# A change to a kernel

A Trainium2 kernel in raw Bass. Each change is traced through the code before it is run; then its result is given, and at the end why.

## The inputs

From the reference program:

~~~python
kernel_name = 'mk_vit_tower_d2_tok_img768_r4_172b73'
~~~

The reference program's inputs, by name, type and shape:

~~~text
x: float32 [128, 3, 64, 64]
L0_tok_ln_gamma: float32 [3840]
L0_tok_ln_beta: float32 [3840]
L0_tok_W: float32 [192, 3840]
L0_tok_b: float32 [192]
L0_attn_w_qkv: float32 [576, 192]
L0_attn_b_qkv: float32 [576]
L0_attn_w_proj: float32 [192, 192]
L0_attn_b_proj: float32 [192]
L0_ffn_gate_w: float32 [192, 4]
L0_ffn_gate_b: float32 [4]
L0_ffn_gate_center: float32 [4]
L0_ffn_w1: float32 [4, 192, 768]
L0_ffn_b1: float32 [4, 768]
L0_ffn_w2: float32 [4, 768, 192]
L0_ffn_b2: float32 [4, 192]
L1_attn_w_key: float32 [512, 192]
L1_attn_w_value: float32 [512, 192]
L1_attn_w_query: float32 [512, 192]
L1_attn_w_gate: float32 [8, 192]
L1_attn_w_out: float32 [192, 512]
L1_ffn_w_fc: float32 [192, 6144]
L1_ffn_w_proj: float32 [6144, 192]
L1_ffn_w_gate: float32 [192, 8]
~~~

## The kernel

This version passes the check below. Parts that the changes do not touch are left out, as marked.

~~~python
from contextlib import ExitStack
import concourse.bass as bass
from concourse import mybir
F32 = mybir.dt.float32
BF16 = mybir.dt.bfloat16
I32 = mybir.dt.int32
I16 = mybir.dt.int16
U32 = mybir.dt.uint32
ALU = mybir.AluOpType
ACT = mybir.ActivationFunctionType
AX = mybir.AxisListType
IMGS, CH, SIDE = 128, 3, 64
PATCH = 16
GRID = SIDE // PATCH
NTOK = GRID * GRID
TOKS = IMGS * NTOK
DIM = 192
# ... lines 18 to 21 left out
HEADS, HD = 12, 16
K1 = DIM - 128
# ... lines 24 to 27 left out
E0, E1 = 4, 8
HID = 768
HCH = HID // 128
# ... lines 31 to 46 left out
TOK_ROWS = (0, 3, 1, 2)
SUM_AT = {"y0": 0, "y3": 6, "m2": 2, "y1": 4, "y2": 0}
TURN_AT = {0: 6, 3: 6, 1: 4, 2: 0}
# ... lines 50 to 60 left out
def build(nc, x_strips, x_blocks, tok_w, tok_w_un, tok_gb, tok_b, consts, qkv_w, qkv_b, proj_w, proj_b,
          gate0_w, gate0_b, ffn0_a, ffn0_b, ffn0_2, ffn0_b2, lin_q, lin_kT, lin_vT, lin_oT, lin_gT,
          gate1_w, ffn1_a, ffn1_b, ffn1_2, rows0, rows1, made0, made1, out):
    with ExitStack() as ctx:
        def sb(name, shape, dt=F32):
            return ctx.enter_context(nc.sbuf_tensor(name, shape, dt))
        sems = {}
        def sem(name):
            if name not in sems:
                sems[name] = ctx.enter_context(nc.semaphore(name))
            return sems[name]
# ... lines 72 to 74 left out
        xT0 = sb("xT0", [128, TOKS])
        xT1 = sb("xT1", [128, TOKS])
        arena = sb("arena", [128, 33024])
        stat = sb("stat", [128, 512])
        def view(off, shape, dt=F32, parts=slice(0, 128)):
# ... lines 80 to 123 left out
        wpT0 = sb("wpT0", [128, DIM], BF16)
        wpT1 = sb("wpT1", [K1 + 3, DIM], BF16)
# ... lines 126 to 129 left out
        pbc = sb("pbc", [128, 2, DIM])
# ... lines 131 to 133 left out
        F0 = dict(n=0, E=E0, sel=1, tiles=TILES0, rows=K1 + 1, w1a=ffn0_a, w1b=ffn0_b, w2=view(f0_at, [E0 * HCH * DIM]),
# ... lines 135 to 140 left out
        b1_all = sb("b1_all", [128, E0 * HCH])
        gate_w0 = [sb("gate0_w0", [128, E0]), sb("gate1_w0", [128, E1])]
        gate_w1 = [sb("gate0_w1", [128, E0]), sb("gate1_w1", [128, E1])]
# ... lines 144 to 161 left out
        wqn = view(at, [4, DIM]); at += 4 * DIM
# ... lines 163 to 169 left out
        wgx0 = view(at, [8, 16]); at += 128
        wgx1 = view(at, [8, 16]); at += 128
        k0bd = view(at, [4, 32]); at += 128
# ... lines 173 to 176 left out
        PT = view(at, [TOKS]); at += TOKS
        ltmp = view(at, [64]); at += 64
        first0 = view(at, [NTOK]); at += NTOK
        first1 = view(at, [NTOK]); at += NTOK
# ... lines 181 to 199 left out
        def one_hot(F):
            cols = 16 * F["E"] * F["sel"]
# ... lines 202 to 207 left out
        S = view(12288, [16, HEADS * 16]); S_odd = view(18432, [16, HEADS * 16])
        v_sb = view(15360, [16, DIM])
        dist = view(21504, [3072], BF16)
        nq = view(23040, [3072], I16)
        rsum, rmin, rmax = view(24576, [192]), view(24768, [192]), stat[:, 288:480]
        Ee = S.rearrange("p a b -> p (a b)")
# ... lines 214 to 221 left out
        ps = ctx.enter_context(nc.psum_tensor("ps", [128, 8, 512], F32))
        def o_of(tq):
            return half_ps[tq // 2][:, 4 * DIM * (tq % 2):4 * DIM * (tq % 2) + 4 * DIM]
        def turned_to(dst, tq):
            return dst[:, 512 * tq:512 * tq + 512].rearrange("p (t j c) -> p j t c", t=4, j=4)
        def turned_from(src):
            return src.rearrange("p (j t c) -> p j t c", t=4, j=4)
        def o1_of(tq):
            return o1[:, 4 * tq:4 * tq + 4, :].rearrange("p j (h d) -> p h j d", h=HEADS)
# ... lines 231 to 236 left out
        def of_row(x, i):
            return x.rearrange("p (b t) -> p b t", t=NTOK)[:, :, 4 * i:4 * i + 4]
        def of_keys(kk, which, i):
            return kk.rearrange("p x (s a t) -> p x s a t", s=4, a=2)[:, :, which, :, 4 * i:4 * i + 4]
        def of_pairs(ap, odd):
            return ap.rearrange("p (x o a t) -> p x o a t", o=2, a=2, t=ap.shape[1] // IMGS)[:, :, odd]
        def turn_bank(stage, i):
            return 2 * (i % 2) + (2 if stage == 3 else 0)
        def xT1_half(stage, i):
            r = 64 * (i % 2) if stage == 2 else 0
            return xT1[r:r + K1, 512 * i:512 * i + 512]
        def lin_ps(t):
            return ps[:, (6, 7, 0)[t // 2 % 3], DIM * (t % 2):DIM * (t % 2) + DIM]
        def gate_ps(n):
            at = 432 + 16 * n
# ... lines 252 to 258 stand in the diff
        def _(sp):
            def weights_in(b):
                if inner(b):
                    sp.dma_start(w_un[:, 3 * b:3 * b + 3, :], tok_w_un[:, 3 * b:3 * b + 3, :]).then_inc(sem(f"w_in{b}"), 16)
# ... lines 263 to 285 left out
            for tile, part, row, n in QKV_TILES:
                sp.dma_start(wnat[part:part + n, tile, :], qkv_w[row:row + n, :]).then_inc(sem("wnat_in"), 16)
                col = 128 * tile + part
                sp.dma_start(wT1[K1:K1 + 1, col:col + n], qkv_b[:, row:row + n]).then_inc(sem("bias_in"), 16)
# ... lines 290 to 294 left out
            sp.dma_start(gate_w0[0][:], gate0_w[0:128, :]).then_inc(sem("gate_in"), 16)
            sp.dma_start(gate_w1[0][0:K1], gate0_w[128:DIM, :]).then_inc(sem("gate_in"), 16)
            sp.dma_start(gate_b[:], gate0_w[DIM:DIM + 1, :].to_broadcast([128, E0])).then_inc(sem("gate_in"), 16)
            sp.dma_start(gate_c[:], gate0_b.to_broadcast([128, E0])).then_inc(sem("gate_in"), 16)
            sp.dma_start(gate_w0[1][:], gate1_w[0:128, :]).then_inc(sem("gate_in"), 16)
            sp.dma_start(gate_w1[1][0:K1], gate1_w[128:DIM, :]).then_inc(sem("gate_in"), 16)
            def rows_out(F):
                for i in range(4):
                    sp.wait_ge(sem("xn_act"), 4 * (1 + F["n"]) + i + 1)
                    sp.dma_start(F["src"].rearrange("(b t) c -> b t c", t=NTOK)[:, 4 * i:4 * i + 4, :],
# ... lines 305 to 326 left out
            sp.dma_start(F0["w2"], ffn0_2).then_inc(sem("ffn_in0"), 16)
            sp.dma_start(b2_all, ffn0_b2.to_broadcast([128, E0 * DIM])).then_inc(sem("b2_in"), 16)
# ... lines 329 to 345 left out
        def _(pool):
            steps = [0]
            def link(ins):
                steps[0] += 1
                ins.then_inc(sem("pool_step"), 1)
                pool.wait_ge(sem("pool_step"), steps[0])
            pool.memset(xT1[K1:128, :], 1.0).then_inc(sem("ones_row"), 1)
# ... lines 353 to 399 left out
        def _(act):
            steps = [0]
            def link(ins):
                steps[0] += 1
                ins.then_inc(sem("act_step"), 1)
                act.wait_ge(sem("act_step"), steps[0])
# ... lines 406 to 454 left out
            def transposed(stage):
                for i in range(4):
                    bank = turn_bank(stage, i)
                    act.wait_ge(sem("xT_ps"), 4 * stage + i + 1)
                    act.activation(xT0[:, 512 * i:512 * i + 512], ps[:, bank, :], ACT.Copy).then_inc(sem("xT0_ready"), 1)
                    act.activation(xT1_half(stage, i), ps[0:K1, bank + 1, :], ACT.Copy).then_inc(sem("xT1_ready"), 1)
            def queries(g, mt):
# ... lines 462 to 467 left out
                elif mt == 1:
                    for x in range(4):
                        ins = act.activation(of_keys(kk0, x, i), src.rearrange("p (x a t) -> p x a t", a=2, t=4), ACT.Copy,
                                             scale=key_mask[x])
# ... lines 472 to 475 left out
            def values(start, end):
                for n in range(12 + start, 12 + end):
                    act.wait_ge(sem("qkv_ps"), n + 1)
                    act.activation(v_sb[:, 2 * (n - 12):2 * (n - 12) + 2, :],
                                   ps[:, V_BANKS[n - 12], 0:2 * DIM].rearrange("p (a b) -> p a b", a=2),
                                   ACT.Copy, scale=0.5).then_inc(sem("v_act"), 1)
            def scores(g):
                act.wait_ge(sem("s_ps"), g + 1)
                src = ps[:, 4 * (g % 2):4 * (g % 2) + 3, :].rearrange("p r (a t c) -> p a t r c", a=2, t=4)
                for odd, (dst, mask) in enumerate(((S, mask_a), (S_odd, mask_b))):
                    ins = act.activation(dst[:, 4 * g:4 * g + 4, :].rearrange("p t (r c) -> p t r c", r=3), src[:, odd], ACT.Copy, scale=mask)
# ... lines 487 to 494 left out
            turned(3)
            for g in (2, 3):
                for mt in QK_PARTS[g]:
# ... lines 498 to 504 stand in the diff
                    act.activation(wrow[:, c, x, :], ones[0:96, :], ACT.Copy, scale=stat[0:96, col:col + 1])
            act.wait_ge(sem("gate_in"), 96)
            for n in range(2):
                act.activation(gate_neg[n][0][:], gate_w0[n][:], ACT.Copy, scale=-1 / DIM)
                ins = act.activation(gate_neg[n][1][:], gate_w1[n][0:K1], ACT.Copy, scale=-1 / DIM)
            ins.then_inc(sem("wproj_ready"), 1)
# ... lines 511 to 519 stand in the diff
                b = part_of[part][1]
                act.activation(vbd[:, b, j, :], v_rows[:, b], ACT.Copy, scale=stat[:, 244 + j:245 + j]).then_inc(sem("v_act"), 1)
            def powers(part):
                act.wait_ge(sem("q_ready"), part + 1)
                act.activation(half_ps[part].bitcast(I32), nq[:, part_of[part][0]], ACT.Copy,
                               scale=8388608.0, bias=157.0 * 8388608.0).then_inc(sem("power_ready"), 1)
            def squares(part):
                c = part_of[part][0]
                act.wait_ge(sem("r_ready"), part + 2)
                act.activation(Ee[:, c], dist[:, c], ACT.Square, scale=-1.0, bias=stat[:, 506:507]).then_inc(sem("power_ready"), 1)
            def guess(part):
                act.wait_ge(sem("exp_int"), part + 1)
                link(act.activation(half_ps[part], Ee[:, part_of[part][0]], ACT.Ln, scale=2.0 ** -30))
                act.activation(half_ps[part], half_ps[part], ACT.Exp, scale=-1.0).then_inc(sem("guess"), 1)
            def thirds(part):
                act.wait_ge(sem("ratio"), part + 1)
# ... lines 536 to 541 stand in the diff
            act.wait_ge(sem("v_act"), 8)
            powers(1)
            squares(1)
            guess(0)
# ... lines 546 to 554 left out
            act.wait_ge(sem("wp_ps"), 1)
            for n in range(2):
                g0, g1 = gate_ps(n)
                act.activation(gate_w0[n][:], g0, ACT.Copy)
                ins = act.activation(gate_w1[n][0:K1], g1, ACT.Copy)
            ins.then_inc(sem("gate_out"), 1)
            act.wait_ge(sem("o_read"), 1)
            act.activation(o_first, half_ps[0], ACT.Copy).then_inc(sem("o_copied"), 1)
            act.wait_ge(sem("scalars"), 2)
            for tq in range(2, 4):
                ins = act.activation(o1_of(tq), o_of(tq).rearrange("p (h j d) -> p h j d", h=HEADS, j=4), ACT.Identity,
                                     bias=stat[:, 10:11], scale=stat[:, 504:505])
            link(ins)
            act.activation(aq[:, 8:16].rearrange("p a b -> p (a b)"), o1[:, 8:16].rearrange("p a b -> p (a b)"), ACT.Relu,
                           bias=stat[:, 505:506]).then_inc(sem("aq_act"), 1)
            for tq in range(4):
                act.wait_ge(sem("aqT_ps"), tq + 1)
                act.activation(turned_to(aqT1[0:K1], tq), turned_from(ps[0:K1, 6 + tq % 2, :].bitcast(BF16)[:, 0:512]),
                               ACT.Copy).then_inc(sem("aq_act"), 1)
            act.wait_ge(sem("scalars"), 3)
            half = pp[:, 8:16].rearrange("p a b -> p (a b)")
            link(act.activation(half, half, ACT.Identity, bias=stat[:, 10:11], scale=stat[:, 7:8]))
            link(act.activation(half, half, ACT.Relu, bias=stat[:, 14:15], scale=-1.0))
            act.activation(half, half, ACT.Identity, bias=stat[:, 9:10], scale=-1.0).then_inc(sem("pp_act"), 1)
            def hot_rows(F):
                hot = in_tile(F)
                act.wait_ge(sem("hot"), F["n"] + 1)
                act.activation(hot[:, :, 1, :], hot[:, :, 0, :], ACT.Copy, scale=cst[:, C_P:C_P + 1]).then_inc(sem("hot_rows"), 1)
            def gelus(F):
                n, N = F["n"], F["tiles"]
                def tile(k, u):
                    at_least(act, sem(f"b_ps{n}"), k - 1)
                    if n == 0:
                        e = act.value_load(te_i[0:1, 3, bass.ds(k, 1)], min_val=0, max_val=(E0 - 1) * HCH)
                    act.wait_ge(sem(f"a_ps{n}"), 2 * k + 2)
                    for half in range(2):
                        if n == 0:
                            for c in range(3 * half, 3 * half + 3):
                                ins = act.activation(hT[:, u % 2, 128 * c:128 * c + 128], ps[:, up_bank(u, half), 128 * (c % 3):128 * (c % 3) + 128],
                                                     ACT.Gelu, bias=b1_all[:, bass.ds(e + c, 1)])
# ... lines 595 to 608 left out
            hot_rows(F0)
            gelus(F0)
            transposed(2)
            act.wait_ge(sem("near_xn"), 6)
            for t in range(NTOK // 2):
                ins = act.activation(h[:, t, :], h[:, t, :], ACT.Identity, bias=stat[:, 480 + t:481 + t], scale=stat[:, 448 + t:449 + t])
            ins.then_inc(sem("h_plus"), 1)
            act.wait_ge(sem("lin_ab"), 1)
            def blocks(rws, bank):
                return ps[rws, bank, :].rearrange("p (c s) -> p c s", c=4)[:, :, 0:32]
# ... lines 619 to 623 left out
            act.activation(stat[:, 501:502], stat[:, 500:501], ACT.Exp, scale=-1.0).then_inc(sem("gate_exp"), 1)
# ... lines 625 to 632 left out
        def _(pe):
            def keep_clock(count, bank=7):
                for _ in range(count):
                    pe.transpose(ps[:, bank, 0:128], ones, ident)
            def transposes(i):
                pe.wait_ge(sem("xn_ready"), i + 1)
                pe.wait_ge(sem("xn_act"), i + 1)
                row = TOK_ROWS[i]
                bank = TURN_AT[row]
# ... lines 642 to 644 left out
                for j in range(4):
                    pe.transpose(ps[:, bank, 128 * j:128 * j + 128], xn[:, 4 * row + j, 0:128], ident)
                for j in range(4):
                    mm = pe.transpose(ps[0:K1, bank + 1, 128 * j:128 * j + 128], xn[:, 4 * row + j, 128:DIM], ident)
                mm.then_inc(sem("xT_ps"), 1)
            def turn_rows(stage, i, ready):
                pe.wait_ge(sem("h_row"), ready)
                if i >= 2:
                    pe.wait_ge(sem("xT0_ready"), 4 * stage + i - 1)
                    pe.wait_ge(sem("xT1_ready"), 4 * stage + i - 1)
                bank = turn_bank(stage, i)
                for j in range(4):
                    pe.transpose(ps[:, bank, 128 * j:128 * j + 128], h[:, 4 * i + j, 0:128], ident)
                for j in range(4):
                    mm = pe.transpose(ps[0:K1, bank + 1, 128 * j:128 * j + 128], h[:, 4 * i + j, 128:DIM], ident)
                mm.then_inc(sem("xT_ps"), 1)
            def logits(F, i):
                n = F["n"]
                if i == 0:
# ... lines 664 to 674 stand in the diff
                pe.wait_ge(sem("mm_ready"), n + 1)
                pe.transpose(ps[0:2, turn_bank, 384:512], stat[:, 0:2], ident).then_inc(sem("mmT_ps"), 1)
                pe.wait_ge(sem("mm_diag"), n + 1)
                pe.matmul(ps[:, bank, 384:386], ones[0:2, :], stat[0:2, 4:6], start=True, stop=True).then_inc(sem("mm_ps"), 1)
# ... lines 679 to 682 left out
            def part(name, j, strip, rows, w, b, c):
                left[name, j] -= 1
                mm = pe.matmul(sum_ps(name, j), xs[rows, strip, 2 * j + b, 128 * c:128 * c + 128], w[rows],
                               start=(name, j // 2) not in opened, stop=left[name, j] == 0, skip_group_check=True)
                opened.add((name, j // 2))
                return mm
# ... lines 689 to 702 left out
            def turned_weights(c, kw):
                for t in range(5):
                    nr = 128 if t < 4 else 64
                    o = ps[0:kw.stop - kw.start, 6 - 4 * c + t // 4, 128 * (t % 4):128 * (t % 4) + nr]
                    mm = pe.transpose(o, wnat[0:nr, t, kw], ident[0:nr, 0:nr])
                return mm
            for n, (name, strip, P) in enumerate((("y0", 1, 1), ("y3", 3, 0), ("m2", 2, 2), ("y1", 1, 0), ("y2", 3, 1))):
# ... lines 710 to 717 left out
                for b in COLS:
# ... lines 719 to 737 left out
                    for c, j in columns(b):
                        w = w_row[:, 3 * (b + 1) + c, :] if P == 2 else w_of(P, b, c)
                        mm = part(name, j, strip, slice(0, 128), w, b, c)
                mm.then_inc(sem("tok_ps"), 1)
# ... lines 742 to 761 left out
            def values(start, end):
                for n in range(start, end):
                    if n in (3, 6):
                        pe.wait_ge(sem("v_act"), n // 3)
                    if n >= 2:
                        pe.wait_ge(sem("s_act"), 3 if n < 4 else 4)
                    for u in range(2):
                        cols = slice(128 * (2 * n + u), 128 * (2 * n + u) + 128)
                        o = ps[:, V_BANKS[n], DIM * u:DIM * u + DIM]
                        pe.matmul(o, xT0[:, cols], wT0[:, 384:576], start=True, stop=False)
                        mm = pe.matmul(o, xT1[0:K1 + 1, cols], wT1[:, 384:576], start=False, stop=True)
                    mm.then_inc(sem("qkv_ps"), 1)
            def scores(g):
# ... lines 775 to 778 left out
                for tl in range(4):
                    for j in range(4):
                        col = 128 * (4 * g + tl) + 32 * j
                        low, high, own = slice(0, 64), slice(64, 128), slice(64 * (j % 2), 64 * (j % 2) + 64)
                        for r, (rows, q, k) in enumerate(((low, q0, kk0[:, col // 32]), (high, q0, kk0[:, col // 32]), (own, q1, kk1[:, col // 64]))):
                            o = ps[32 * j:32 * j + 32, 4 * (g % 2) + r, :].rearrange("p (a t s m) -> p a t s m", a=2, t=4, s=4)[:, :, tl]
                            mm = pe.matmul(o.rearrange("p a s m -> p s a m"), q[rows, col:col + 32],
                                           k[rows].rearrange("p (s a m) -> p s a m", s=4, a=2), start=True, stop=True, skip_group_check=True)
                mm.then_inc(sem("s_ps"), 1)
# ... lines 788 to 795 left out
            values(0, 3)
            spread(0, 0, 1)
            values(3, 8)
            pe.wait_ge(sem("wproj_ready"), 1)
            pe.wait_ge(sem("s_dve"), 4)
            pe.wait_ge(sem("v_act"), 8)
# ... lines 802 to 809 left out
            for n in range(2):
                for x, (o, rows, w) in enumerate(zip(gate_ps(n), (128, K1), (gate_w0[n], gate_w1[n]))):
                    pe.matmul(o, ident[0:rows, 0:rows], w[0:rows], start=True, stop=False, skip_group_check=True)
                    pe.matmul(o, ones[:, 0:rows], gate_neg[n][0][:], start=False, stop=False, skip_group_check=True)
                    pe.matmul(o, ones[0:K1, 0:rows], gate_neg[n][1][:], start=False, stop=True, skip_group_check=True)
            pe.transpose(ps[:, 4, 400:400 + E0 * HCH], b1_rows[:], ident[0:E0 * HCH, 0:E0 * HCH]).then_inc(sem("wp_ps"), 1)
            pe.wait_ge(sem("v_act"), 8)
            for tq in range(4):
                pe.wait_ge(sem("wTr_ready"), tq + 1)
                pe.wait_ge(sem("v_act"), 12 if tq < 2 else 16)
                o = o_of(tq)
                for hd in range(HEADS):
                    for tt in range(4):
                        T = 4 * tq + tt
                        mm = pe.matmul(o[32 * tt:32 * tt + 32, 64 * hd:64 * hd + 64], wTr[:, T * HEADS + hd, :],
                                       vbd[:, T * HEADS + hd].rearrange("p j d -> p (j d)"), start=True, stop=True, skip_group_check=True)
                mm.then_inc(sem("o_ps"), 1)
# ... lines 827 to 834 stand in the diff
                    pe.wait_ge(sem("aq_act"), tq)
                for j in range(4):
                    mm = pe.transpose(psb[6 + tq % 2][0:K1, 128 * j:128 * j + 128], aq[:, 4 * tq + j, 128:DIM], identb)
                mm.then_inc(sem("aqT_ps"), 1)
# ... lines 839 to 845 stand in the diff
                o = ps[:, t // 2, DIM * (t % 2):DIM * (t % 2) + DIM]
                pe.matmul(o, a0[:, :, t], wpT0[:], start=True, stop=False)
                mm = pe.matmul(o, a1[:, :, t], wpT1[:], start=False, stop=True)
                if t % 2:
                    mm.then_inc(sem("p_ps"), 1)
            spread(2, 6, 7)
            def router(F):
                n, E = F["n"], F["E"]
                pe.wait_ge(sem("chosen"), n + 1)
                cols = E * 16 * F["sel"]
                pe.matmul(ps[:, 6, 0:cols], ones_bf[:], one_hot(F), start=True, stop=True)
                pe.matmul(ps[:, 5, 0:cols], below_bf[:], one_hot(F), start=True, stop=True).then_inc(sem("rank_ps"), 1)
                pe.wait_ge(sem("hot"), n + 1)
                pe.wait_ge(sem("hot_rows"), n + 1)
                for c in range(16 * F["sel"]):
                    if c % 4 == 0:
                        pe.wait_ge(sem("placed"), 4 * n + c // 4 + 1)
                    mm = pe.matmul(ps[:, 7, 0:2 * F["tiles"]], place[:, c, :], in_tile(F)[:, c].rearrange("p a k -> p (a k)"),
                                   start=(c == 0), stop=(c == 16 * F["sel"] - 1))
                mm.then_inc(sem("inverse_ps"), 1)
            def experts(F):
                n, N, rows = F["n"], F["tiles"], F["rows"]
# ... lines 868 to 872 left out
                def up(k, u, j):
# ... lines 874 to 876 left out
                    for c in range(HCH):
                        pe.matmul(ps[:, up_bank(u, c // 3), 128 * (c % 3):128 * (c % 3) + 128], w_up[:, u, 128 * c:128 * c + 128],
                                  sT[:, u, 0:128], start=(c % 3 == 0), stop=False, skip_group_check=True)
                def rest(u):
                    for c in range(3):
                        cols = slice(128 * c, 128 * c + 128)
                        w = w_up[:, u, HID + 128 * c:HID + 128 * c + 128]
                        m0 = pe.matmul(ps[:, up_bank(u, 0), cols], w[0:64], sT[0:64, u, 128:256], start=False, stop=True,
                                       skip_group_check=True)
                        m1 = pe.matmul(ps[:, up_bank(u, 1), cols], w[64:128], sT[64:128, u, 128:256], start=False, stop=True,
                                       skip_group_check=True)
                    m0.then_inc(sem(f"a_ps{n}"), 1)
                    m1.then_inc(sem(f"a_ps{n}"), 1)
                def expert_of(k):
                    return pe.value_load(te_i[0:1, 1, bass.ds(k, 1)], min_val=0, max_val=(F["E"] - 1) * HCH * DIM)
                def down(k, u, e2):
# ... lines 893 to 895 left out
                    for c in range(HCH):
                        mm = pe.matmul(ps[:, result_bank(k, N), 0:DIM], hT[:, u % 2, 128 * c:128 * c + 128], F["w2"][:, bass.ds(e2 + DIM * c, DIM)],
                                       start=(c == 0), stop=(c == HCH - 1))
                    mm.then_inc(sem(f"b_ps{n}"), 1)
# ... lines 900 to 928 left out
                pe.wait_ge(sem(f"ffn_in{n}"), 16 if n == 0 else 16 * E1 // 2)
                triples_of(pe, N, step)
                if N % 3:
                    down(N - 1, (N - 1) % 6, expert_of(N - 1))
            pe.wait_ge(sem("scalars"), 3)
            keep_clock(18)
# ... lines 935 to 943 stand in the diff
            experts(F0)
            last = TILES0 - 1
            pe.wait_ge(sem(f"y_st0{last % 3}"), 16 * (last // 3 + 1))
            keep_clock(16)
            for i in range(4):
                turn_rows(2, i, 3 + i)
# ... lines 950 to 953 left out
            pe.wait_ge(sem("xT1_ready"), 12)
            pe.wait_ge(sem("lin_in"), 128)
            pe.wait_ge(sem("lin_set"), 1)
# ... lines 957 to 974 stand in the diff
                mm = pe.matmul(ps[32 * c:32 * c + 32, 7, 0:DIM], v0bd[:, c, :], woT[:, c, :], start=True, stop=True)
            mm.then_inc(sem("lin_ab"), 1)
            pe.wait_ge(sem("lin_a"), 1)
            for half in range(2):
                for n in range(2):
                    tb = 2 * half + n
                    pe.matmul(ps[:, 2 + tb, :], A0, xT0[:, 512 * tb:512 * tb + 512], start=True, stop=False)
                for n in range(2):
                    tb, rws = 2 * half + n, slice(64 * n, 64 * n + 64)
                    pe.matmul(ps[:, 2 + tb, :], A1[rws], xT1[rws, 512 * tb:512 * tb + 512], start=False,
                              stop=True).then_inc(sem("lin_s"), 1)
            def out_products(i):
                pe.wait_ge(sem("lin_p"), i + 1)
                for t in range(4 * i, 4 * i + 4):
                    if t >= 6 and t % 2 == 0:
                        pe.wait_ge(sem("h_row"), 6 + t // 2 - 2)
                    mm = pe.matmul(lin_ps(t), PT[:, 128 * t:128 * t + 128], Bo, start=True, stop=True)
                    if t % 2:
                        mm.then_inc(sem("lin_o"), 1)
            out_products(0)
            out_products(1)
            turn_rows(3, 0, 8)
# ... lines 997 to 1007 stand in the diff
            experts(F1)
        @block.vector
        def _(dve):
            steps = [0]
            def link(ins):
                steps[0] += 1
                ins.then_inc(sem("dve_step"), 1)
                dve.wait_ge(sem("dve_step"), steps[0])
# ... lines 1016 to 1022 left out
            def layer_norm(i):
# ... lines 1024 to 1037 left out
                for j in range(2):
                    ins = dve.tensor_scalar(xn[:, 4 * i + j, :], h[:, 4 * i + j, :], mv[:, j, 0:1], y[:, j:j + 1],
                                            ALU.subtract, ALU.mult)
                ins.then_inc(sem("xn_ready"), 1)
            st = stat[:, 288:384].rearrange("p (a b) -> p a b", a=NTOK)
# ... lines 1043 to 1046 left out
            def layer_norms(ins):
                mv = stat[:, 384:416].rearrange("p (a b) -> p a b", a=NTOK)
# ... lines 1049 to 1051 left out
                for t in range(NTOK):
# ... lines 1053 to 1059 left out
            for n, (P, b) in enumerate(TRIPLES):
# ... lines 1061 to 1063 left out
                rows = slice(64, 128) if P == 0 else slice(0, 64)
# ... lines 1065 to 1160 left out
            def less(n, strip):
                dve.wait_ge(sem("tok_ps"), n + 1)
                dve.wait_ge(sem("x_in2"), 16)
                for odd in (1, 0):
                    dve.tensor_tensor(xs[:, strip, odd::2], xs[:, strip, odd::2], xs[:, 2, odd::2],
                                      ALU.subtract).then_inc(sem("x_less"), 1)
# ... lines 1167 to 1205 left out
            dve.tensor_copy(of_row(xT1[0:K1], i), ps[0:K1, TURN_AT[i] + 1, :].rearrange("p (j b) -> p b j", j=4)
# ... lines 1207 to 1210 left out
            dve.tensor_tensor(gate_b[:], gate_b[:], gate_c[:], ALU.subtract)
# ... lines 1212 to 1219 left out
            dve.tensor_tensor(stat[:, 264:268], stat[:, 248:252], stat[:, 249:253], ALU.subtract)
            projection_rows()
            def scores(g):
# ... lines 1223 to 1227 left out
                dve.wait_ge(sem("s_dve"), g + 1)
                ins = dve.tensor_reduce(rmax[:, 48 * g:48 * g + 48], S[:, 4 * g:4 * g + 4, :].rearrange("p t (s m) -> p (t s) m", m=16),
                                        AX.X, ALU.max)
                if g == 3:
# ... lines 1232 to 1241 stand in the diff
                dve.wait_ge(sem("mm_ps"), n + 1)
                link(dve.tensor_copy(stat[:, 12:14], ps[:, bank, 384:386]))
                link(dve.tensor_tensor(stat[:, 6:7], stat[:, 12:13], stat[:, 13:14], ALU.add))
                link(dve.tensor_scalar(stat[:, 6:7], stat[:, 6:7], 1 / 15, FQ_EPS, ALU.mult, ALU.max))
                link(dve.reciprocal(stat[:, 7:8], stat[:, 6:7]))
                link(dve.tensor_scalar(stat[:, 8:9], stat[:, 13:14], stat[:, 7:8], ROUND, ALU.mult, ALU.add))
                if n < 2:
                    dve.tensor_scalar(ninv, stat[:, 7:8], -1.0, None, ALU.mult)
                    dve.tensor_scalar(stat[:, 505:506], stat[:, 8:9], -1.0, 15.0, ALU.mult, ALU.add).then_inc(sem("scalars"), 1)
                else:
                    link(dve.tensor_scalar(stat[:, 9:10], stat[:, 8:9], -1.0, ROUND + 15, ALU.mult, ALU.add))
                    dve.tensor_scalar(stat[:, 14:15], stat[:, 9:10], ROUND, None, ALU.add).then_inc(sem("scalars"), 1)
                dve.wait_ge(sem("scalars"), n + 1)
# ... lines 1255 to 1260 stand in the diff
            link(dve.tensor_tensor(stat[:, 284:285], scale, scale, ALU.mult))
            link(dve.reciprocal(stat[:, 285:286], stat[:, 284:285]))
            link(dve.tensor_scalar(raw[:, 2:3], stat[:, 285:286], 1.0 / 0.35815147, None, ALU.mult))
            link(dve.tensor_scalar(fl, raw, ROUND, ROUND, ALU.add, ALU.subtract))
            link(dve.tensor_tensor(gt, fl, raw, ALU.is_gt))
            link(dve.tensor_tensor(fl, fl, gt, ALU.subtract))
# ... lines 1267 to 1273 left out
            link(dve.tensor_tensor(k_sq, stat[:, 508:509], k_sq, ALU.subtract))
# ... lines 1275 to 1277 left out
            def rows(ap):
                return ap.rearrange("p (a b) -> p a b", b=16)
            part_of = [(slice(1536 * x, 1536 * x + 1536), slice(96 * x, 96 * x + 96)) for x in range(2)]
            def across(ap, part):
                return ap[:, part_of[part][1]].unsqueeze(2).to_broadcast([128, 96, 16])
# ... lines 1283 to 1289 stand in the diff
            def exponentials(part):
                c, b = part_of[part]
                dve.wait_ge(sem("power_ready"), 2 * part + 2)
                dve.scalar_tensor_tensor(Ee[:, c], Ee[:, c], k_sq, half_ps[part], ALU.add, ALU.mult).then_inc(sem("exp_int"), 1)
                dve.wait_ge(sem("exp_int"), part + 1)
                link(dve.tensor_reduce(rsum[:, b], rows(Ee[:, c]), AX.X, ALU.add))
            def ratios(part):
                R = Ee[:, part_of[part][0]]
                dve.wait_ge(sem("guess"), part + 1)
                link(dve.scalar_tensor_tensor(R, R, 2.0 ** -30, half_ps[part], ALU.mult, ALU.mult))
                link(dve.scalar_tensor_tensor(R, R, 2.0, half_ps[part], ALU.subtract, ALU.mult))
                dve.scalar_tensor_tensor(rows(R.bitcast(I32)), rows(R), -2.0 ** -30, across(rsum, part), ALU.mult,
                                         ALU.mult).then_inc(sem("ratio"), 1)
            def weights(part):
                R = rows(Ee[:, part_of[part][0]])
# ... lines 1305 to 1311 left out
                for tq in range(2):
                    quarter = slice(48 * tq, 48 * tq + 48)
                    at = 96 * part + 48 * tq
# ... lines 1315 to 1323 stand in the diff
            exponentials(0)
            exponentials(1)
            ratios(0)
# ... lines 1327 to 1329 left out
            for part in range(2):
                dve.wait_ge(sem("o_ps"), 2 * part + 2)
                dve.tensor_reduce(stat[:, 240 + part:241 + part], half_ps[part], AX.X, ALU.max)
# ... lines 1333 to 1364 stand in the diff
                                               pbc[:, 0:1, :].to_broadcast([128, 2, DIM]), 1.0, -3e38, ALU.mult, ALU.max,
                                               stat[:, 232 + b:233 + b])
                if b in (4, 7):
# ... lines 1368 to 1371 left out
            level_scalars(2, stat[:, 232:240], 2, 6, 7)
            for c in range(2):
                half = flat(pp[:, 8 * c:8 * c + 8])
                if c == 0:
                    link(dve.tensor_scalar(half, half, inv, ROUND, ALU.mult, ALU.add))
                    link(dve.tensor_scalar(half, half, stat[:, 14:15], ROUND, ALU.min, ALU.subtract))
# ... lines 1378 to 1380 left out
                dve.scalar_tensor_tensor(hs, half, scale, hs, ALU.mult, ALU.add).then_inc(sem("h_row"), 1)
                dve.wait_ge(sem("h_row"), c + 1)
                ins = ln_stats(4 * c, 4 + 12 * c)
            def choose(oh, p, most, ge, idx, E):
                iota = cst[:, C_IOTA:C_IOTA + E].unsqueeze(1).to_broadcast([128, NTOK, E])
                link(dve.tensor_reduce(most, p, AX.X, ALU.max))
                link(dve.tensor_tensor(ge, p, most.unsqueeze(2).to_broadcast([128, NTOK, E]), ALU.is_ge))
                link(dve.scalar_tensor_tensor(ge, ge, -8.0, iota, ALU.mult, ALU.add))
                link(dve.tensor_reduce(idx, ge, AX.X, ALU.min))
                return dve.scalar_tensor_tensor(oh, iota, 8.0, idx.unsqueeze(2).to_broadcast([128, NTOK, E]),
                                                ALU.subtract, ALU.is_equal)
            def route(F):
                n, E, sel, N = F["n"], F["E"], F["sel"], F["tiles"]
                cols, per = E * 16 * sel, 16 * sel
                lg = rt[:, 0:16 * E].rearrange("p (t e) -> p t e", e=E)
                ge = rt[:, 256:256 + 16 * E].rearrange("p (t e) -> p t e", e=E)
                a16, b16, c16, d16 = (rt[:, 384 + 16 * x:400 + 16 * x] for x in range(4))
                chosen = one_hot(F)
                oh = chosen.rearrange("p (e t s) -> p s t e", e=E, s=sel)
                dve.wait_ge(sem("lg_ps"), n + 1)
                link(dve.tensor_tensor(lg, lg_of(n, E), stat[:, 464:480].unsqueeze(2).to_broadcast([128, NTOK, E]), ALU.mult))
                if n == 0:
                    link(dve.tensor_tensor(lg, lg, gate_b[:].unsqueeze(1).to_broadcast([128, NTOK, E]), ALU.add))
                    ins = choose(oh[:, 0], lg, a16, ge, b16, E)
                else:
                    link(choose(oh[:, 0], lg, a16, ge, b16, E))
                    link(dve.scalar_tensor_tensor(lg, oh[:, 0], -1e30, lg, ALU.mult, ALU.add))
                    ins = choose(oh[:, 1], lg, c16, ge, b16, E)
                ins.then_inc(sem("chosen"), 1)
                if n:
                    dve.tensor_tensor(d16, c16, a16, ALU.subtract).then_inc(sem("soft_in"), 1)
                dve.wait_ge(sem("rank_ps"), n + 1)
                tot, sums = rt[:, 768:768 + cols], ps[:, 6, 0:cols]
# ... lines 1414 to 1422 left out
                r3 = inc.rearrange("p (e s) -> p e s", e=E)
# ... lines 1424 to 1432 left out
                dve.tensor_tensor(hot[:, :, 0, :], cst[:, C_TILE:C_TILE + N].unsqueeze(1).to_broadcast(wide),
                                  tile.unsqueeze(2).to_broadcast(wide), ALU.is_equal).then_inc(sem("hot"), 1)
# ... lines 1435 to 1441 left out
                col, row, g = (rt[:, 256 + 40 * x:256 + 40 * x + N] for x in range(3))
# ... lines 1443 to 1448 left out
                dve.tensor_scalar(from_i[:, 0:N], row, 1.0 / sel, 0.0, ALU.mult, ALU.max).then_inc(sem("places"), 1)
# ... lines 1450 to 1459 left out
                dve.scalar_tensor_tensor(to_i[:, 0:N], row, 0.5 * n, none, ALU.add, ALU.add).then_inc(sem("places"), 1)
# ... lines 1461 to 1511 left out
            dve.tensor_tensor(wqn, wqn, mean.unsqueeze(2).to_broadcast([128, 4, DIM]), ALU.add).then_inc(sem("lin_set"), 1)
# ... lines 1513 to 1536 left out
            dve.tensor_tensor(first1[0:K1], first1[0:K1], fm[0:K1], ALU.add).then_inc(sem("first_x"), 1)
# ... lines 1538 to 1651 left out
def kernel(**inputs):
# ... lines 1653 to 1656 left out
    args = {n: nc.dram_tensor(n, a.shape, F32, kind="ExternalInput").ap() for n, a in arrays.items()}
    args["out"] = nc.dram_tensor("out", (IMGS, NTOK, DIM), F32, kind="ExternalOutput").ap()
    for n, tiles in enumerate((TILES0, TILES1)):
        args[f"rows{n}"] = nc.dram_tensor(f"rows{n}", (TOKS, DIM), F32).ap()
        args[f"made{n}"] = nc.dram_tensor(f"made{n}", ((n + 1) * TOKS + 128 * tiles, DIM), F32).ap()
# ... lines 1662 to 1664 left out
~~~

## The check

Each version is built for the chip and then run in the instruction-level simulator with its race detector on. The run must end, and the outputs must be finite and agree with the reference within bounds. A version can fail by a data race, a semaphore race, a deadlock, NaN or inf, wrong values, a read of memory that it has not written, or a refusal by the build. The simulator fills memory that was never written with NaN and refuses most reads of bytes that still belong to an earlier tile.

## Change 1, to the kernel above

~~~diff
--- before.py
+++ after.py
@@ -252,7 +252,13 @@
             E = (E0, E1)[n]
             return ps[:, 4, at:at + E], ps[0:K1, 4, at + E:at + 2 * E]
         def lg_of(n, E):
-            return ps[:, (4, 1)[n], 0:NTOK * E].rearrange("p (t e) -> p t e", e=E)
+            return logit_ps(n)[:, :, 0, :]
+        def logit_ps(n):
+            banks = (ps[:, 4:8, :].rearrange("p a b -> p (a b)"), ps[:, 1, :])[n]
+            return banks.rearrange("p (t r e) -> p t r e", t=NTOK, e=(E0, E1)[n])
+        def repeated(ap, width):
+            n = ap.shape[1]
+            return ap.unsqueeze(1).to_broadcast([ap.shape[0], width // n, n])
         def qk_ps(n, parts):
             return ps[parts, QK_BANKS[n % 4], :]
         @block.sync
@@ -498,7 +504,7 @@
                     queries(g, mt)
             for g in range(4):
                 scores(g)
-            values(0, 4)
+            values(0, 2)
             act.wait_ge(sem("wrow_in"), 1)
             for c in range(2):
                 for x, col in ((0, 69 + 16 + c), (1, 96 + c), (2, 98 + c)):
@@ -511,9 +517,8 @@
             act.wait_ge(sem("scalars"), 1)
             part_of = [(slice(1536 * x, 1536 * x + 1536), slice(96 * x, 96 * x + 96)) for x in range(2)]
             Sh = Ee[:, 1536:3072]
-            link(act.activation(Sh, Sh, ACT.Identity, bias=stat[:, 10:11], scale=stat[:, 504:505]))
-            act.activation(dist[:, 1536:3072], Sh, ACT.Relu, bias=stat[:, 505:506]).then_inc(sem("lev_act"), 1)
-            act.wait_ge(sem("lev_act"), 1)
+            act.activation(Sh, Sh, ACT.Identity, bias=stat[:, 10:11], scale=stat[:, 504:505]).then_inc(sem("lev_act"), 1)
+            values(2, 4)
             v_rows = v_sb.rearrange("p t (h d) -> p (t h) d", h=HEADS)
             def on_diagonal(j, part):
                 act.wait_ge(sem("r_ready"), 1)
@@ -536,6 +541,7 @@
                 c = part_of[part][0]
                 act.activation(Ee[:, c], Ee[:, c].bitcast(I32), ACT.Copy, scale=4 / 3).then_inc(sem("thirds"), 1)
             values(4, 6)
+            act.wait_ge(sem("v_act"), 3)
             powers(0)
             squares(0)
             values(6, 8)
@@ -664,11 +670,11 @@
                     pe.wait_ge(sem("gate_set"), 2)
                 pe.wait_ge(sem("xT0_ready"), 4 * (1 + 2 * n) + i + 1)
                 pe.wait_ge(sem("xT1_ready"), 4 * (1 + 2 * n) + i + 1)
-                lg = lg_of(n, F["E"])
+                lg, width = logit_ps(n), (128, 32)[n]
                 for t in range(4 * i, 4 * i + 4):
                     cols = slice(128 * t, 128 * t + 128)
-                    pe.matmul(lg[:, t, :], xT0[:, cols], gate_w0[n][:], start=True, stop=False, skip_group_check=True)
-                    mm = pe.matmul(lg[:, t, :], xT1[:, cols], gate_w1[n][:], start=False, stop=True, skip_group_check=True)
+                    pe.matmul(lg[:, t, :], xT0[:, cols], repeated(gate_w0[n][:], width), start=True, stop=False, skip_group_check=True)
+                    mm = pe.matmul(lg[:, t, :], xT1[:, cols], repeated(gate_w1[n][:], width), start=False, stop=True, skip_group_check=True)
                 if i == 3:
                     mm.then_inc(sem("lg_ps"), 1)
             def spread(n, bank, turn_bank):
@@ -827,8 +833,9 @@
             pe.wait_ge(sem("gate_out"), 1)
             spread(1, 4, 3)
             pe.wait_ge(sem("aq_ready"), 1)
-            pe.wait_ge(sem("aq_act"), 1)
             for tq in range(4):
+                if tq == 2:
+                    pe.wait_ge(sem("aq_act"), 1)
                 for j in range(4):
                     pe.transpose(psb[AQ_BANKS[tq]][:, 128 * j:128 * j + 128], aq[:, 4 * tq + j, 0:128], identb)
                 if tq >= 2:
@@ -839,7 +846,7 @@
             pe.wait_ge(sem("aqT_ready"), 4)
             pe.wait_ge(sem("aq_act"), 5)
             pe.wait_ge(sem("ones_row"), 2)
-            pe.wait_ge(sem("wp_ready"), 1)
+            pe.wait_ge(sem("wp_ready"), 2)
             a0 = aqT0.rearrange("p (b t) -> p b t", t=NTOK)
             a1 = aqT1[0:K1 + 3].rearrange("p (b t) -> p b t", t=NTOK)
             for t in range(NTOK):
@@ -935,9 +942,9 @@
             turn_rows(1, 0, 1)
             turn_rows(1, 1, 1)
             logits(F0, 0)
-            logits(F0, 1)
             turn_rows(1, 2, 2)
             turn_rows(1, 3, 2)
+            logits(F0, 1)
             logits(F0, 2)
             logits(F0, 3)
             router(F0)
@@ -957,18 +964,19 @@
             pe.wait_ge(sem("first_x"), 1)
             for bank, w0, w1 in ((4, wkT0, wkT1), (5, wvT0, wvT1)):
                 for c in range(4):
-                    o = ps[:, bank, 128 * c:128 * c + NTOK]
-                    pe.matmul(o, w0[:, 128 * c:128 * c + 128], first0, start=True, stop=False)
-                    mm = pe.matmul(o, w1[:, 128 * c:128 * c + 128], first1, start=False, stop=True)
+                    o = ps[:, bank, 128 * c:128 * c + 128].rearrange("p (r t) -> p r t", t=NTOK)
+                    pe.matmul(o, w0[:, 128 * c:128 * c + 128], repeated(first0, 128), start=True, stop=False)
+                    mm = pe.matmul(o, w1[:, 128 * c:128 * c + 128], repeated(first1, 128), start=False, stop=True)
                 mm.then_inc(sem("lin_kv"), 1)
-            pe.matmul(ps[:, 6, 0:NTOK], wgx0.rearrange("p a b -> p (a b)"), first0, start=True, stop=False)
-            pe.matmul(ps[:, 6, 0:NTOK], wgx1.rearrange("p a b -> p (a b)"), first1, start=False,
+            o = ps[:, 6, 0:128].rearrange("p (r t) -> p r t", t=NTOK)
+            pe.matmul(o, wgx0.rearrange("p a b -> p (a b)"), repeated(first0, 128), start=True, stop=False)
+            pe.matmul(o, wgx1.rearrange("p a b -> p (a b)"), repeated(first1, 128), start=False,
                       stop=True).then_inc(sem("lin_kv"), 1)
             pe.wait_ge(sem("lin_bd"), 1)
             for cols, rws, bank in ((slice(0, 128), slice(0, 128), 0), (slice(128, DIM), slice(0, K1), 1)):
                 for c in range(4):
-                    mm = pe.matmul(ps[rws, bank, 128 * c:128 * c + 32], wqn[:, c, cols], k0bd[:, c, :], start=True, stop=True,
-                                   skip_group_check=True)
+                    mm = pe.matmul(ps[rws, bank, 128 * c:128 * c + 128].rearrange("p (r s) -> p r s", s=32), wqn[:, c, cols],
+                                   repeated(k0bd[:, c, :], 128), start=True, stop=True, skip_group_check=True)
             mm.then_inc(sem("lin_ab"), 1)
             pe.wait_ge(sem("lin_bd"), 2)
             for c in range(4):
@@ -997,11 +1005,11 @@
             out_products(2)
             pe.wait_ge(sem("lin_p"), 4)
             turn_rows(3, 1, 10)
+            out_products(3)
             logits(F1, 0)
-            out_products(3)
             turn_rows(3, 2, 12)
+            turn_rows(3, 3, 14)
             logits(F1, 1)
-            turn_rows(3, 3, 14)
             logits(F1, 2)
             logits(F1, 3)
             router(F1)
@@ -1232,10 +1240,12 @@
                     link(ins)
             for g in range(4):
                 scores(g)
-            def level_scalars(n, tops, cols, bank, turn_bank):
+            def level_scalars(n, tops, cols, bank, turn_bank, meanwhile=None):
                 dve.tensor_reduce(stat[:, 0:1], tops, AX.X, ALU.max)
                 dve.tensor_reduce(stat[:, 1:2], stat[:, 256:256 + cols], AX.X, ALU.max if n else ALU.min,
                                   negate=(n == 0)).then_inc(sem("mm_ready"), 1)
+                if meanwhile:
+                    meanwhile()
                 dve.wait_ge(sem("mmT_ps"), n + 1)
                 link(dve.tensor_reduce(stat[0:2, 2:3], ps[0:2, turn_bank, 384:512], AX.X, ALU.max))
                 dve.tensor_scalar(stat[0:2, 4:6], ident[0:2, 0:2], stat[0:2, 2:3], None, ALU.mult).then_inc(sem("mm_diag"), 1)
@@ -1255,6 +1265,8 @@
             ninv, from_top, b_half, k_sq = (stat[:, x:x + 1] for x in range(504, 508))
             level_scalars(0, rmax, 4, 0, 1)
             scale, inv, shift = stat[:, 6:7], stat[:, 7:8], stat[:, 9:10]
+            near_zero = stat[:, 498:499]
+            dve.tensor_scalar(near_zero, from_top, -1.0, None, ALU.mult)
             raw, fl, gt = stat[:, 272:275], stat[:, 276:279], stat[:, 280:283]
             dve.tensor_scalar(raw[:, 0:1], inv, -0.6931, None, ALU.mult)
             dve.tensor_scalar(raw[:, 1:2], inv, 0.96963238 / 0.35815147, None, ALU.mult)
@@ -1283,7 +1295,7 @@
             def quotients(part):
                 c = part_of[part][0]
                 d = dist[:, c]
-                link(dve.tensor_tensor(rows(d), rows(d), across(rmin, part), ALU.subtract))
+                link(dve.scalar_tensor_tensor(rows(d), rows(Ee[:, c]), near_zero, across(rmin, part), ALU.max, ALU.subtract))
                 dve.tensor_scalar(nq[:, c], d, inv_x0, 0.46875, ALU.mult, ALU.add).then_inc(sem("q_ready"), 1)
                 dve.wait_ge(sem("q_ready"), part + 1)
                 dve.scalar_tensor_tensor(d, nq[:, c], neg_x0, d, ALU.mult, ALU.add).then_inc(sem("r_ready"), 1)
@@ -1315,9 +1327,8 @@
                     dve.transpose(flat(wTr[:, at:at + 48, :]),
                                   wx[:, quarter].rearrange("p a b c -> p (a b c)")).then_inc(sem("wTr_ready"), 1)
             link(dve.tensor_scalar(rmin, rmax, ninv, ROUND, ALU.mult, ALU.add))
-            dve.tensor_scalar(rmin, rmin, from_top, 0.0, ALU.add, ALU.max)
+            dve.tensor_scalar(rmin, rmin, near_zero, None, ALU.max)
             link(dve.tensor_scalar(Ee[:, 0:1536], Ee[:, 0:1536], ninv, ROUND, ALU.mult, ALU.add))
-            link(dve.tensor_scalar(dist[:, 0:1536], Ee[:, 0:1536], from_top, 0.0, ALU.add, ALU.max))
             quotients(0)
             dve.wait_ge(sem("lev_act"), 1)
             quotients(1)
@@ -1333,32 +1344,34 @@
                 ins = dve.tensor_reduce(stat[:, 256 + part:257 + part], half_ps[part], AX.X, ALU.min, negate=True)
                 ins.then_inc(sem("o_read"), 1)
             dve.wait_ge(sem("o_read"), 2)
-            level_scalars(1, stat[:, 240:242], 2, 4, 3)
+            def projection_copies():
+                dve.wait_ge(sem("gate_out"), 1)
+                dve.wait_ge(sem("wp_ps"), 1)
+                dve.tensor_copy(wpT0[:], ps[:, 3, :].bitcast(BF16)[:, 0:DIM])
+                dve.tensor_copy(wpT1[0:K1, :], ps[0:K1, 3, :].bitcast(BF16)[:, DIM:2 * DIM])
+                dve.tensor_copy(b1_all[:], ps[:, 4, 400:400 + E0 * HCH])
+            level_scalars(1, stat[:, 240:242], 2, 4, 3, projection_copies)
             dve.wait_ge(sem("o_copied"), 1)
             for tq in range(2):
                 ins = dve.tensor_scalar(o1_of(tq), o_first[:, 768 * tq:768 * tq + 768].rearrange("p (h j d) -> p h j d", h=HEADS, j=4), ninv, ROUND, ALU.mult, ALU.add)
             link(ins)
             dve.tensor_scalar(flat(aq[:, 0:8]), flat(o1[:, 0:8]), from_top, 0.0, ALU.add, ALU.max).then_inc(sem("aq_ready"), 1)
-            dve.wait_ge(sem("gate_out"), 1)
             r3 = slice(K1, K1 + 3)
             row, top = pbc[r3, 1, :], low[r3, 0, 0:96].bitcast(BF16)
-            dve.wait_ge(sem("wp_ps"), 1)
             link(dve.tensor_scalar(stat[:, 14:15], from_top, -1.0, ROUND, ALU.mult, ALU.subtract))
             link(dve.tensor_scalar(row, ps[r3, 4, DIM:2 * DIM], stat[r3, 14:15], None, ALU.mult))
-            dve.tensor_copy(wpT0[:], ps[:, 3, :].bitcast(BF16)[:, 0:DIM])
             link(dve.scalar_tensor_tensor(row, ps[r3, 3, DIM:2 * DIM], ninv[r3], row, ALU.mult, ALU.add))
-            dve.tensor_copy(wpT1[0:K1, :], ps[0:K1, 3, :].bitcast(BF16)[:, DIM:2 * DIM])
             for u in range(2):
                 link(dve.tensor_copy(top, row))
                 link(dve.scalar_tensor_tensor(row, top, stat[r3, 268 + u:269 + u], row, ALU.mult, ALU.add))
-            dve.tensor_copy(wpT1[r3, :], row)
-            dve.tensor_copy(b1_all[:], ps[:, 4, 400:400 + E0 * HCH])
-            dve.tensor_scalar(pbc[:, 0, :], ps[:, 4, 0:DIM], scale, -1.0, ALU.mult, ALU.mult).then_inc(sem("wp_ready"), 1)
+            dve.tensor_copy(wpT1[r3, :], row).then_inc(sem("wp_ready"), 1)
             for tq in range(4):
                 dve.wait_ge(sem("aqT_ps"), tq + 1)
                 dve.tensor_copy(turned_to(aqT0, tq), turned_from(ps[:, AQ_BANKS[tq], :].bitcast(BF16)[:, 0:512])
                                 ).then_inc(sem("aqT_ready"), 1)
-            dve.wait_ge(sem("wp_ready"), 1)
+                if tq == 1:
+                    dve.tensor_scalar(pbc[:, 0, :], ps[:, 4, 0:DIM], scale, -1.0, ALU.mult, ALU.mult).then_inc(sem("wp_ready"), 1)
+            dve.wait_ge(sem("wp_ready"), 2)
             for b in range(8):
                 dve.wait_ge(sem("p_ps"), b + 1)
                 ins = dve.tensor_tensor_reduce(pp[:, 2 * b:2 * b + 2, :], ps[:, b, 0:2 * DIM].rearrange("p (a c) -> p a c", a=2),
~~~

### Trace

1. The hunks in order.
- `logit_ps` spreads logits n=0 over banks 4-7 and n=1 over bank 1; `repeated` broadcasts an operand.
- ACT `values(0, 4)` is split. The levels step loses its link, its Relu into `dist`, and its own wait. A `v_act` 3 wait precedes `powers(0)`.
- The `logits` matmuls get wider.
- PE `aq_act` 1 moves to tq 2, and `wp_ready` goes from 1 to 2.
- The order of turns, logits and `out_products` changes.
- The lin matmuls are widened in banks 4, 5, 6, 0 and 1.
- DVE gains `meanwhile` and `near_zero` at stat 498. `quotients` reads `Ee`.
- The projection copies move into `level_scalars(1)`, and `pbc` moves into the aqT loop.

2. Shapes of the logits. For n=0, 2048 columns = 16 x 32 x 4, and `repeated(gate_w0, 128)` is [128, 32, 4]. Each t takes 128 columns and four fill a bank, so none crosses a bank. For n=1, 512 = 16 x 4 x 8, width 32 gives [128, 4, 8]. `lg_of` takes r = 0, giving [128, 16, E]. Each start/stop pair is adjacent, so clearing the bank's written bits costs nothing. Shapes agree.

3. Are banks 4-7 free at `logits(F0, 0)`? `turn_rows(1, 0, 1)` waits for `h_row` 1. That follows `level_scalars(2, ...)`, which follows all eight reads of the projection banks. Turns of stage 1 use banks 0-3. The router writes 6 and 5 only after `chosen`, which comes after the linked read of `lg`. Free.

4. Reordered turns. Stage 1, i=2 waits for `xT0_ready` 5 and i=3 for 6; `logits(F0, 1)` waits for 6. In stage 3, `out_products(3)` waits for `h_row` 10 and 11 and writes banks 6 and 7; turns use 2-5; logits use 1. `turn_rows(3, 3, 14)` waits for `xT0_ready` 14, given by ACT's i=1. No cycle appears.

5. Lin matmuls. `first0` is [128, 16], repeated 8 times, matching `(r t)` with t=16. `k0bd[:, c, :]` is 32 wide and repeated 4 times. `blocks` reads 0:32 of each 128. The first copies sit where the old results sat.

6. `values(0, 2)` on ACT: can PE starve? PE n=3 needs `v_act` 1 and n=6 needs 2; both come from the first two. ACT then waits for `scalars` 1, which needs `spread(0, 0, 1)` after PE n=2, and n=2 needs only `s_act` 3. `wproj_ready` is given before that wait. No deadlock.

7. Levels arithmetic. Before: max(a + f, 0) - max(b + f, 0). Now: max(a, -f) - max(b, -f), with -f = `near_zero`. Those are equal, and integers up to 15 are exact in the bf16 `dist`. `near_zero` is written before many links and read after them. `quotients(1)` reads `Sh` after `lev_act` 1. `squares` overwrites `Ee` after `r_ready`. Values hold. Whether stat 498 has another user lies in lines left out.

8. Projection copies in `level_scalars(1, ..., 4, 3, projection_copies)`. DVE issues the reduce with `.then_inc(sem("mm_ready"), 1)`, then waits for `gate_out` and `wp_ps`, then reads `ps[:, 3, :]` for `wpT0` and `wpT1`. PE, past `gate_out` 1, waits only for `mm_ready` 2 and issues `pe.transpose(ps[0:2, turn_bank, 384:512], ...)` with turn_bank 3. Does anything order that write against the DVE reads? `mm_ready` fires before the copies, and PE's next wait, `mm_diag`, stands after the transpose. Nothing does. The bytes are disjoint (fp32 columns 0:192 against 384:512), but bank 3 and quadrant 0 are shared. The Trainium skill's PSUM page states that two engines on one bank and quadrant at once raise a collision, whatever the columns. Previously the copies came after `scalars`, so after the transpose.

9. The bank 4 part: `b1_all` is read before the DVE instruction that raises `mm_diag`, and PE writes bank 4 after it. ACT's gate reads end before `gate_out`. That part is ordered.

10. The moved `aq_act` wait. At tq=0 PE now has only `aq_ready` 1 and writes `psb[AQ_BANKS[0]]`, then `psb[6 + tq % 2][0:K1, ...]`, that is bank 6; at tq=1, bank 7. Who still reads those banks? ACT does, after `scalars` 2: `o1_of(tq), o_of(tq)` for tq 2 and 3, from `half_ps[1]`. Its completion was what `aq_act` 1 announced.

11. Where is `half_ps[1]`? Its definition is left out. `o_of` shows 2 x 768 = 1536 columns per half, three banks. Banks 3 and 4 hold the `wp` and gate results through the o products, leaving 0-2 and 5-7. The order of halves follows from `v_act` 3 before `powers(0)`: V n=2 waits for `s_act` 3, the release of group 2's banks 0-2, and `powers(0)` needs that read done, while `powers(1)` waits for all 8. So half 0 is 0-2 and half 1 is 5-7.

12. Does `aq_ready` imply the ACT read? DVE raises it after `o_copied` 1 (half 0 only) and its own level work. ACT raises `o_copied` before reading half 1. So PE's bank 6 write at tq=0, bf16 columns 0:512 = fp32 0:256, lands on partitions 0:64 of bytes that ACT may still read. No semaphore orders them. This is the same bytes, not merely the same bank.

13. `wp_ready` 2: one increment comes from `wpT1[r3]`, one from `pbc` at tq=1. The latter waits for `aqT_ps` 2, which PE gives before its wait. It reads bank 4, outside the banks later transposes use. It completes.

14. Weighing. Two unordered pairs are found: the bank 3 transpose against DVE's projection reads, and the bank 6/7 transposes against ACT's reads of `half_ps[1]`. Step 8 is met first where banks are compared; step 12 overlaps in bytes, resting on the inferred bank layout. Both are races. Wrong values could follow from the second, but the detector should report the race first. The forecast is a data race.

Verdict before the run: it fails with a data race (chance of passing: 5 in 100).

### Result

The version failed with a data race.

~~~text
PsumBankConflict: PSUM bank conflict (core 0): PE WRITE(ps) and the earlier DVE READ(ps) both use PSUM bank 3, partitions 0-31, and nothing orders them: the earlier instruction is DVE instruction #401 and engine PE is only synchronized with DVE instructions through #399.
Prior Instruction I-7775 : DVE TensorCopy out=[dt.bfloat16@wpT1_set:[[192, 64], [1, 192]]] in=[dt.bfloat16@ps_set+3264:[[8192, 64], [1, 192]]] 
Current Instruction I-4099 :  PE Matmult wait:S[mm_ready]>=2 out=[dt.float32@ps_set+1920:[[4096, 2], [1, 128]]] in=[dt.float32@cst_set:[[919, 128], [1, 128]], dt.float32@stat_set:[[512, 128], [1, 2]]] start_tensor_calc=True stop_tensor_calc=True is_transpose=True tile_size=(128, 32) tile_position=(0, 0)  update:S[mmT_ps]++1
~~~

## Trying a fix

Step 8 found this: I-4099 is the PE transpose into bank 3 that waits for `mm_ready` 2, and I-7775 is the `wpT1` copy, DVE #401, past the synchronized #399. The copies must follow `mmT_ps`, and `b1_all` must avoid the bank 4 product. Step 12's unordered bank 6 write is mended as well.

~~~diff
--- before.py
+++ after.py
@@ -834,7 +834,6 @@
             spread(1, 4, 3)
             pe.wait_ge(sem("aq_ready"), 1)
+            pe.wait_ge(sem("aq_act"), 1)
             for tq in range(4):
-                if tq == 2:
-                    pe.wait_ge(sem("aq_act"), 1)
                 for j in range(4):
                     pe.transpose(psb[AQ_BANKS[tq]][:, 128 * j:128 * j + 128], aq[:, 4 * tq + j, 0:128], identb)
@@ -1245,9 +1244,9 @@
                 dve.tensor_reduce(stat[:, 1:2], stat[:, 256:256 + cols], AX.X, ALU.max if n else ALU.min,
                                   negate=(n == 0)).then_inc(sem("mm_ready"), 1)
-                if meanwhile:
-                    meanwhile()
                 dve.wait_ge(sem("mmT_ps"), n + 1)
                 link(dve.tensor_reduce(stat[0:2, 2:3], ps[0:2, turn_bank, 384:512], AX.X, ALU.max))
                 dve.tensor_scalar(stat[0:2, 4:6], ident[0:2, 0:2], stat[0:2, 2:3], None, ALU.mult).then_inc(sem("mm_diag"), 1)
+                if meanwhile:
+                    meanwhile()
                 dve.wait_ge(sem("mm_ps"), n + 1)
                 link(dve.tensor_copy(stat[:, 12:14], ps[:, bank, 384:386]))
@@ -1350,5 +1349,4 @@
                 dve.tensor_copy(wpT0[:], ps[:, 3, :].bitcast(BF16)[:, 0:DIM])
                 dve.tensor_copy(wpT1[0:K1, :], ps[0:K1, 3, :].bitcast(BF16)[:, DIM:2 * DIM])
-                dve.tensor_copy(b1_all[:], ps[:, 4, 400:400 + E0 * HCH])
             level_scalars(1, stat[:, 240:242], 2, 4, 3, projection_copies)
             dve.wait_ge(sem("o_copied"), 1)
@@ -1366,4 +1364,5 @@
                 link(dve.scalar_tensor_tensor(row, top, stat[r3, 268 + u:269 + u], row, ALU.mult, ALU.add))
             dve.tensor_copy(wpT1[r3, :], row).then_inc(sem("wp_ready"), 1)
+            dve.tensor_copy(b1_all[:], ps[:, 4, 400:400 + E0 * HCH])
             for tq in range(4):
                 dve.wait_ge(sem("aqT_ps"), tq + 1)
~~~

The bank 3 copies now start after `mmT_ps` 2, while PE writes only bank 4 until the projections, which wait for `wp_ready` 2. The `b1_all` read follows `mm_ps` and precedes the `pbc` increment. The restored `aq_act` wait keeps banks 6 and 7 from ACT's reads. No semaphore count changes and no wait cycle appears. The remaining risk is another user of stat 498 or a bank held by left-out lines. Chance of passing: 83 in 100.

The patched version passed the check.

The pass confirms that the patched order satisfies the detector; the patched version was not run on a chip. It cures the bank 3 fault and keeps the two bank 3 copies inside `level_scalars`, but gives up their overlap with the transpose; the `b1_all` copy now stands after `level_scalars`. The restored `aq_act` wait rests on a layout in left-out lines; untested alone, it gives up the early start and also waits for the Relu. "PE writes only bank 4 until the projections" is false: the `aq` transposes write banks 6 and 7, among others.

## Why change 1 failed

The deciding rule is in the Trainium skill's PSUM page: two engines on one bank and quadrant at once collide, whatever the columns. Before the change the copies came after `level_scalars`, so the `mmT_ps` wait inside it put them after the transpose. On a chip, overlap would raise `PSUM_COLLISION` and could spoil the weight reads (not run).

The trace in hindsight. Step 8 decided it: it named the pair, the bank, the quadrant and the missing order.

Step 11 inferred the layout of `half_ps`, whose definition is left out. Step 12's second race was not reported in the failing run. The patched version closes it by taking the `aq_act` wait back before the first `aq` transpose, but the patched order was not run without that wait, and the failing run reported only the bank 3 pair; the layout stays unprinted, so that race is likely, not shown. Step 13's claim that bank 4 lies outside the later transposes rests on the left-out `AQ_BANKS`. Step 7 left the use of stat column 498 open; the pass makes a clash there unlikely.

To carry over. When PSUM accesses are moved into the gap between a semaphore increment and the next wait, check which bank and quadrant the engine released by that increment reads or writes, even where the columns are disjoint.
